# A change to a kernel

A Trainium2 kernel in raw Bass. Each change is traced through the code before it is run; then its result is given, and at the end why.

## The inputs

From the reference program:

~~~python
kernel_name = 'mk_gnn_preln_d4_gnn_r64_c431f0'
~~~

The reference program's inputs, by name, type and shape:

~~~text
x: float32 [50000, 128]
src: int32 [25000]
dst: int32 [25000]
edge_attr_128: float32 [25000, 128]
L0_gnn_W1: float32 [128, 128]
L0_gnn_b1: float32 [128]
L0_gnn_W2: float32 [128, 128]
L0_gnn_b2: float32 [128]
L0_gnn_gamma: float32 [128]
L0_gnn_beta: float32 [128]
L1_gnn_Wl1: float32 [128, 512]
L1_gnn_Wr1: float32 [128, 512]
L1_gnn_att1: float32 [4, 128]
L1_gnn_b1: float32 [128]
L1_gnn_g1: float32 [128]
L1_gnn_be1: float32 [128]
L1_gnn_Wl2: float32 [128, 512]
L1_gnn_Wr2: float32 [128, 512]
L1_gnn_att2: float32 [4, 128]
L1_gnn_b2: float32 [128]
L1_gnn_g2: float32 [128]
L1_gnn_be2: float32 [128]
L2_gnn_W_n: float32 [4, 128, 64]
L2_gnn_a_src: float32 [4, 64]
L2_gnn_a_dst: float32 [4, 64]
L2_gnn_mlp_W1: float32 [256, 256]
L2_gnn_mlp_b1: float32 [256]
L2_gnn_mlp_W2: float32 [256, 128]
L2_gnn_mlp_b2: float32 [128]
~~~

## The kernel

This version passes the check below. Parts that the changes do not touch are left out, as marked.

~~~python
import numpy as np
from contextlib import ExitStack
import concourse.bass as bass
from concourse import mybir
F32 = mybir.dt.float32
I32 = mybir.dt.int32
ALU = mybir.AluOpType
ACT = mybir.ActivationFunctionType
AX = mybir.AxisListType
P = 128
D = 128
H = 4
SUB = 4
TILE = P * SUB
K = 7
# ... lines 16 to 28 left out
class Phase:
    def __init__(self, nc, name):
        self.nc, self.name, self.stack, self.used = nc, name, ExitStack(), []
# ... lines 32 to 34 left out
    def __exit__(self, *error):
        if error[0] is None:
# ... lines 37 to 44 left out
    def ps(self, name, shape, dt=F32):
        return self.stack.enter_context(self.nc.psum_tensor(self.name + name, shape, dt))
# ... lines 47 to 50 left out
    def sbs(self, name, shape, dt=F32, n=K):
        return [self.sb(f"{name}{k}", shape, dt) for k in range(n)]
# ... lines 53 to 63 left out
    nt, flat = g.NTE, g.EP // P
    with Phase(nc, "prepare_indices_") as m:
        idx = g.idx
        nxt = m.sb("nxt", [P, nt, SUB], I32)
        dstf, nxtf, same, lastf = (m.sb(n, [P, nt, SUB]) for n in ("dstf", "nxtf", "same", "lastf"))
        rowi = m.sb("rowi", [P, 3, flat], I32)
        rowf = m.sb("rowf", [P, 3, flat])
        keep = m.sb("keep", [P, 2, flat])
        loaded, loaded_rows, steps = m.sem("loaded"), m.sem("loaded_rows"), m.sem("steps")
        idx_made, keep_made, stored = m.sem("idx_made"), m.sem("keep_made"), m.sem("stored")
        with nc.Block() as block:
            @block.sync
            def _(sp):
                tiles = lambda x: x.rearrange("t p s -> p t s")
                with nc.allow_non_contiguous_dma("four indices a run"):
                    sp.dma_start(idx[:, :, 0:4], tiles(g.src_t)).then_inc(loaded, 16)
                    sp.dma_start(idx[:, :, 4:8], tiles(g.dst_t)).then_inc(loaded, 16)
                    sp.dma_start(nxt[:, :, :], tiles(g.nxt_t)).then_inc(loaded, 16)
                for j, row in enumerate((g.dst_r, g.prev_r, g.next_r)):
                    sp.dma_start(rowi[:, j, :], row.rearrange("o (p j) -> (o p) j", p=P)).then_inc(loaded_rows, 16)
                sp.wait_ge(keep_made, 1)
                sp.dma_start(g.KEEP.rearrange("o (p j) -> (o p) j", p=P), keep[:, 0, :]).then_inc(stored, 16)
                sp.dma_start(g.KEEPN.rearrange("o (p j) -> (o p) j", p=P), keep[:, 1, :]).then_inc(stored, 16)
                sp.wait_ge(idx_made, 1)
                sp.dma_start(g.IDX.rearrange("t p s -> p t s"), idx[:, :, :]).then_inc(stored, 16)
                sp.wait_ge(stored, 3 * 16)
            @block.vector
            def _(dve):
                count = [0]
                def step(instruction):
                    count[0] += 1
                    instruction.then_inc(steps, 1)
                    dve.wait_ge(steps, count[0])
                dve.wait_ge(loaded_rows, 3 * 16)
                step(dve.tensor_copy(rowf[:, :, :], rowi[:, :, :]))
                dve.tensor_tensor(keep[:, 0, :], rowf[:, 0, :], rowf[:, 1, :], ALU.is_equal)
                dve.tensor_tensor(keep[:, 1, :], rowf[:, 0, :], rowf[:, 2, :], ALU.is_equal).then_inc(keep_made, 1)
                dve.wait_ge(loaded, 3 * 16)
                dve.tensor_copy(dstf[:, :, :], idx[:, :, 4:8])
                dve.memset(idx[:, :, 12:16], 0)
                step(dve.tensor_copy(nxtf[:, :, :], nxt[:, :, :]))
                step(dve.tensor_tensor(same[:, :, :], dstf[:, :, :], nxtf[:, :, :], ALU.is_equal))
                step(dve.scalar_tensor_tensor(out=lastf[:, :, :], in0=same[:, :, :], scalar=float(g.NP), in1=dstf[:, :, :],
                                              op0=ALU.mult, op1=ALU.add))
                dve.tensor_copy(idx[:, :, 8:12], lastf[:, :, :]).then_inc(idx_made, 1)
def wait_alone(eng, sem, value, own):
    eng.wait_ge(sem, value)
    eng.sem_inc(own, 1)
def gather(pool, out, table, index):
    return pool.indirect_dma_start(out=out, out_offset=None, in_=table,
                                   in_offset=bass.IndirectOffsetOnAxis(ap=index, axis=0))
def scatter_last(pool, table, index, rows, bound):
    return pool.indirect_dma_start(out=table, out_offset=bass.IndirectOffsetOnAxis(ap=index, axis=0),
                                   in_=rows, in_offset=None, bounds_check=bound, oob_is_err=False)
def make_identity(pool, ident, made, cleared):
    pool.memset(ident[:, :], 0.0).then_inc(cleared, 1)
    pool.wait_ge(cleared, 1)
# ... lines 121 to 127 stand in the diff
        self.stats_done, self.own, self.mv_done = (m.sem(f"{name}_{n}") for n in ("stats_done", "own", "mv_done"))
        self.std_done, self.rstd_done, self.shift_done = (m.sem(f"{name}_{n}") for n in ("std_done", "rstd_done", "shift_done"))
    def take_stats(self, dve, x, k):
        for a in range(SUB):
            last = dve.bn_stats(out=self.stats[k][:, a, :], in_=x[:, a, :])
        last.then_inc(self.stats_done, 1)
    def moments(self, dve, k, done):
        dve.wait_ge(self.stats_done, done)
        dve.sem_inc(self.own, 1)
        for a in range(SUB):
            last = dve.bn_aggr(out=self.mv[k][:, a, :], in_=self.stats[k][:, a, :])
        last.then_inc(self.mv_done, 1)
    def root(self, act, k, done, eps):
        act.wait_ge(self.mv_done, done)
        act.activation(self.std[k][:, :], self.mv[k][:, :, 1], ACT.Sqrt, bias=eps[:, :]).then_inc(self.std_done, 1)
    def scales(self, dve, k, done):
        self.invert(dve, k, done)
# ... lines 145 to 154 stand in the diff
            last = act.activation(out[:, a, :], x[:, a, :], func,
                                  bias=self.shift[k][:, a:a + 1], scale=self.rstd[k][:, a:a + 1])
        return last
def past(eng, sem, value):
    if not isinstance(value, int) or value > 0:
        eng.wait_ge(sem, value)
def pipeline(eng, bodies, tiles, steps):
    def at(t, i, first):
        for lag, step in steps:
            k = t - lag
            if 0 <= k < tiles:
                step(k, i)
            elif k < 0 and not first:
                step(tiles + k, i - 1)
    for t in range(tiles):
        at(t, 0, True)
    if bodies > 1:
        with eng.Fori(1, bodies) as i:
            for t in range(tiles):
                at(t, i, False)
    for t in range(tiles, tiles + max(lag for lag, _ in steps)):
        at(t, bodies - 1, True)
def slot(k):
    return 2 if k == K - 1 else k % 2
def slot_before(k, i):
    earlier = [j for j in range(k) if slot(j) == slot(k)]
    if earlier:
        return earlier[-1], i
    return max(j for j in range(K) if slot(j) == slot(k)), i - 1
def rows_freed(eng, scattered, start, k, i):
    kb, ib = slot_before(k, i)
    if not isinstance(ib, int) or ib >= 0:
        eng.wait_ge(scattered[kb], (ib + 1) * 64 + start)
def slot_uses(k, i):
    return i if slot(k) == 2 else i * (K // 2) + k // 2
def slot_tiles(slot):
    return (K + 1 - slot) // 2
def run_bodies(eng, nb, body):
    with eng.Fori(0, nb) as i:
        body(i)
def turns(k, i):
    return i * (NB // RING) + k // RING
def node_stream(sp, nb, load, freed, store, lag):
    def load_next(k, i):
        if k < NB - RING or not isinstance(i, int) or i < nb - 1:
            freed(k, i)
            load((k + RING) % NB, i + (k + RING) // NB)
    for k in range(RING):
        load(k, 0)
    for t in range(NB):
        load_next(t, 0)
        if t >= lag:
            store(t - lag, 0)
    if nb > 2:
        with sp.Fori(1, nb - 1) as i:
            for t in range(NB):
                load_next(t, i)
# ... lines 212 to 216 left out
def gine_edges(nc, g):
    nb = g.NTE // K
    fills = g.NP // (TILE * K)
    with Phase(nc, "gine_edges_") as m:
        ident, eps, zero = m.sb("ident", [P, P]), m.sb("eps", [P, 1]), m.sb("zero", [P, K * TILE])
        idx = m.sbs("idx", [P, 16], I32)
        hs, ea, msg = m.sbs("hs", [P, SUB, D]), m.sbs("ea", [P, SUB, D]), m.sbs("msg", [P, SUB, D])
        keep, msgT, sumT, rows = (m.sbs(n, [P, TILE]) for n in ("keep", "msgT", "sumT", "rows"))
        turned = [m.ps(f"turned{j}", [P, TILE]) for j in range(2)]
        back = [m.ps(f"back{j}", [P, TILE]) for j in range(2)]
        norm = Norm(m, "norm")
# ... lines 228 to 234 left out
        with nc.Block() as block:
# ... lines 236 to 279 left out
            def _(dve):
# ... lines 281 to 284 left out
                def moments(k, i):
                    dve.wait_ge(hs_in[k], i * 64 + (64 + hs0))
                    norm.take_stats(dve, hs[k], k)
                    norm.moments(dve, k, i * K + k + 1)
                def scan(k, i):
                    n = i * K + k
                    dve.wait_ge(msgT_made, n + 1)
                    past(dve, scanned, n)
                    dve.tensor_tensor_scan(sumT[k][:, :], keep[k][:, :], msgT[k][:, :],
                                           sumT[k - 1][:, TILE - 1:TILE], ALU.mult, ALU.add).then_inc(scanned, 1)
                def add(k, i):
                    norm.scales(dve, k, i * K + k + 1)
                    dve.wait_ge(h_made, i * K + k + 1)
                    dve.wait_ge(tile_in[k], (i + 1) * 32)
                    dve.tensor_tensor(msg[k][:, :, :], hs[k][:, :, :], ea[k][:, :, :], ALU.add).then_inc(msg_made, 1)
                pipeline(dve, nb, K, [(0, moments), (1, scan), (0, add)])
            @block.tensor
            def _(pe):
                pe.wait_ge(ident_made, 1)
                def turn(k, i):
                    n = i * K + k
                    pe.wait_ge(msg_made, n + 1)
                    past(pe, msgT_made, n - 1 if k else n)
                    for s in range(SUB):
                        last = pe.transpose(turned[k % 2][:, s * P:(s + 1) * P], msg[k][:, s, :], ident[:, :])
                    last.then_inc(msgT_psum, 1)
                def turn_back(k, i):
                    n = i * K + k
                    pe.wait_ge(scanned, n + 1)
                    past(pe, rows_made, n - 1 if k else n)
                    for s in range(SUB):
                        last = pe.transpose(back[k % 2][:, s * P:(s + 1) * P], sumT[k][:, s * P:(s + 1) * P], ident[:, :])
                    last.then_inc(back_psum, 1)
                pipeline(pe, nb, K, [(1, turn_back), (0, turn)])
            @block.scalar
            def _(act):
                act.wait_ge(eps_set, 1)
                def normalize(k, i):
                    act.wait_ge(norm.shift_done, i * K + k + 1)
                    norm.apply(act, hs[k], hs[k], k, ACT.Relu).then_inc(h_made, 1)
                def copy_turned(k, i):
                    act.wait_ge(msgT_psum, i * K + k + 1)
                    act.activation(msgT[k][:, :], turned[k % 2][:, :], ACT.Relu).then_inc(msgT_made, 1)
                def copy_back(k, i):
                    act.wait_ge(back_psum, i * K + k + 1)
                    past(act, agg_out[k], i * 64 + agg0)
                    act.activation(rows[k][:, :], back[k % 2][:, :], ACT.Copy).then_inc(rows_made, 1)
                pipeline(act, nb, K, [
                    (0, lambda k, i: norm.root(act, k, i * K + k + 1, eps)),
                    (1, copy_back), (0, normalize), (0, copy_turned)])
def gine_mlp(nc, g):
    nb = g.NTN // NB
    rows_each = g.NP // P
    flat = lambda t: t[:, :, :].rearrange("p a d -> p (a d)")
    with Phase(nc, "gine_mlp_") as m:
        ident = m.sb("ident", [P, P])
        w1, w2, b1, b2 = m.sb("w1", [D, D]), m.sb("w2", [D, D]), m.sb("b1", [D, 1]), m.sb("b2", [D, 1])
        gamma, beta, eps = m.sb("gamma", [D, 1]), m.sb("beta", [D, 1]), m.sb("eps", [P, 1])
        x, agg, h, s = (m.sbs(n, [P, SUB, D]) for n in ("x", "agg", "h", "s"))
        sT, hidT, yT = m.sbs("sT", [P, TILE]), m.sbs("hidT", [P, TILE]), m.sbs("yT", [P, TILE])
        y_stats, y_mv, y_std = m.sb("y_stats", [P, g.NTN, 6]), m.sb("y_mv", [P, 2]), m.sb("y_std", [P, 1])
# ... lines 346 to 352 stand in the diff
            m.sem(n) for n in ("h_made", "s_made", "turned_done", "sT_made", "hid_done", "hidT_made", "y_done", "yT_made", "y_measured"))
        own, steps, y_root, mv_ready = m.sem("own"), m.sem("steps"), m.sem("y_root"), m.sem("mv_ready")
        with nc.Block() as block:
            @block.sync
            def _(sp):
                def load(k, i):
                    r, n = k % RING, i * NB + k
                    sp.dma_start(x[r][:, :, :], node_rows(g.x, n)).then_inc(tile_in[r], 16)
                    sp.dma_start(agg[r][:, :, :], node_rows(g.AGG, n)).then_inc(tile_in[r], 16)
                    if k == 0 and isinstance(i, int) and i == 0:
                        for dst, src in ((w1, g.w1T), (w2, g.w2T), (b1, g.b1), (b2, g.b2), (gamma, g.gamma), (beta, g.beta)):
                            sp.dma_start(dst[:, :], src).then_inc(weights_in, 16)
                    if k == 6 and isinstance(i, int) and i == 0:
                        sp.wait_ge(self_made, 1)
                        sp.dma_start(g.POS.rearrange("(p j) w -> p j w", p=P), self_row[:, :, :]).then_inc(self_out, 16)
                def freed(k, i):
                    sp.wait_ge(s_made, i * NB + k + 1)
                def store(k, i):
                    r, n = k % RING, i * NB + k
                    sp.wait_ge(yT_made, n + 1)
                    sp.dma_start(g.YT[bass.ds(n, 1), :, :].rearrange("t p j -> (t p) j"), yT[r][:, :]).then_inc(y_out[r], 16)
                node_stream(sp, nb, load, freed, store, 5)
                for r in range(RING):
                    sp.wait_ge(y_out[r], 16 * turns(r, nb))
            @block.gpsimd
            def _(pool):
                make_identity(pool, ident, ident_made, cleared)
                def add(k, i):
                    r, n = k % RING, i * NB + k
                    past(pool, turned_done, n + 1 - RING)
                    pool.wait_ge(h_made, n + 1)
                    pool.tensor_tensor(flat(s[r]), flat(h[r]), flat(agg[r]), ALU.add).then_inc(s_made, 1)
                pool.iota(self_row[:, :, :], pattern=[[1, rows_each], [0, 16]], base=0, channel_multiplier=rows_each).then_inc(self_made, 1)
                pool.iota(edge_row[:, :, :, :], pattern=[[TILE, g.NTE], [1, 2], [0, 16]], base=g.NP, channel_multiplier=SUB).then_inc(edge_made, 1)
                for n in range(g.NTN):
                    add(n % NB, n // NB)
                    if n == 0:
                        pool.wait_ge(edge_made, 1)
                        wait_alone(pool, self_out, 16, steps_own)
                    e, c = n // 2, n % 2
                    scatter_last(pool, g.POS[:, :], g.idx[:, e, 8 + c:9 + c], edge_row[:, e, c, :], g.NP - 1).then_inc(g.placed, 16)
                pool.wait_ge(g.placed, 16 * g.NTN)
            @block.vector
            def _(dve):
                dve.memset(eps[:, :], EPS).then_inc(eps_set, 1)
                dve.wait_ge(weights_in, 6 * 16)
                def take_stats(k, i):
                    r = k % RING
                    dve.wait_ge(tile_in[r], 32 * (turns(k, i) + 1))
                    norm.take_stats(dve, x[r], r)
                def copy_y(k, i):
                    r, n = k % RING, i * NB + k
                    dve.wait_ge(y_done, n + 1)
                    past(dve, y_out[r], 16 * turns(k, i))
                    dve.tensor_scalar(yT[r][:, :], y[k % 2][:, :], b2[:, :], None, ALU.add).then_inc(yT_made, 1)
                def measure_y(k, i):
                    n = i * NB + k
                    dve.wait_ge(yT_made, n + 1)
                    dve.bn_stats(out=y_stats[:, bass.ds(n, 1), :].rearrange("p t c -> p (t c)"), in_=yT[k % RING][:, :]).then_inc(y_measured, 1)
                pipeline(dve, nb, NB, [
                    (0, take_stats),
                    (9, copy_y),
                    (1, lambda k, i: norm.moments(dve, k % RING, i * NB + k + 1)),
                    (3, lambda k, i: norm.scales(dve, k % RING, i * NB + k + 1)),
# ... lines 417 to 429 left out
                dve.reciprocal(y_std[:, :], y_std[:, :]).then_inc(steps, 1)
                dve.wait_ge(steps, 1)
                dve.tensor_tensor(g.bn_scale[:, :], y_std[:, :], gamma[:, :], ALU.mult).then_inc(steps, 1)
                dve.wait_ge(steps, 2)
                dve.tensor_tensor(g.bn_shift[:, :], y_mv[:, 0:1], g.bn_scale[:, :], ALU.mult).then_inc(steps, 1)
                dve.wait_ge(steps, 3)
                dve.tensor_tensor(g.bn_shift[:, :], beta[:, :], g.bn_shift[:, :], ALU.subtract)
            @block.tensor
            def _(pe):
                pe.wait_ge(ident_made, 1)
                pe.wait_ge(weights_in, 6 * 16)
                def turn(k, i):
                    r, n = k % RING, i * NB + k
                    pe.wait_ge(s_made, n + 1)
                    past(pe, sT_made, n - 1)
                    for a in range(SUB):
                        last = pe.transpose(turned[k % 2][:, a * P:(a + 1) * P], s[r][:, a, :], ident[:, :])
                    last.then_inc(turned_done, 1)
                def first(k, i):
                    n = i * NB + k
                    pe.wait_ge(sT_made, n + 1)
                    past(pe, hidT_made, n - 1)
                    pe.matmul(hid[k % 2][:, :], w1[:, :], sT[k % RING][:, :], start=True, stop=True).then_inc(hid_done, 1)
                def second(k, i):
                    n = i * NB + k
                    pe.wait_ge(hidT_made, n + 1)
                    past(pe, yT_made, n - 1)
                    pe.matmul(y[k % 2][:, :], w2[:, :], hidT[k % RING][:, :], start=True, stop=True).then_inc(y_done, 1)
                pipeline(pe, nb, NB, [(0, turn), (1, first), (2, second)])
            @block.scalar
            def _(act):
                act.wait_ge(eps_set, 1)
                act.wait_ge(weights_in, 6 * 16)
                def normalize(k, i):
                    r, n = k % RING, i * NB + k
                    act.wait_ge(norm.shift_done, n + 1)
                    past(act, s_made, n + 1 - RING)
                    norm.apply(act, h[r], x[r], r, ACT.Relu).then_inc(h_made, 1)
                def copy_turned(k, i):
                    n = i * NB + k
                    act.wait_ge(turned_done, n + 1)
                    past(act, hid_done, n + 1 - RING)
                    act.activation(sT[k % RING][:, :], turned[k % 2][:, :], ACT.Copy).then_inc(sT_made, 1)
                def hidden(k, i):
                    n = i * NB + k
                    act.wait_ge(hid_done, n + 1)
                    past(act, y_done, n + 1 - RING)
                    act.activation(hidT[k % RING][:, :], hid[k % 2][:, :], ACT.Relu, bias=b1[:, :]).then_inc(hidT_made, 1)
                pipeline(act, nb, NB, [
                    (0, lambda k, i: norm.root(act, k % RING, i * NB + k + 1, eps)),
                    (2, normalize), (4, copy_turned), (6, hidden)])
                act.wait_ge(mv_ready, 1)
                act.activation(y_std[:, :], y_mv[:, 1:2], ACT.Sqrt, bias=eps[:, :]).then_inc(y_root, 1)
def gine_finish(nc, g):
    nb = g.NTN // NB
    with Phase(nc, "gine_finish_") as m:
        ident, eps = m.sb("ident", [P, P]), m.sb("eps", [P, 1])
        x, yT, bT = m.sbs("x", [P, SUB, D]), m.sbs("yT", [P, TILE]), m.sbs("bT", [P, TILE])
        x1, h1, x1_beta = (m.sbs(n, [P, SUB, D]) for n in ("x1", "h1", "x1_beta"))
# ... lines 489 to 495 stand in the diff
        with nc.Block() as block:
            @block.sync
            def _(sp):
                for a in range(SUB):
                    broadcast_rows(sp, beta[:, a, :], g.conv_norms[1][2], beta_in)
                def load(k, i):
                    r, n = k % RING, i * NB + k
                    sp.dma_start(x[r][:, :, :], node_rows(g.x, n)).then_inc(tile_in[r], 16)
                    sp.dma_start(yT[r][:, :], g.YT[bass.ds(n, 1), :, :].rearrange("t p j -> (t p) j")).then_inc(tile_in[r], 16)
                def freed(k, i):
                    sp.wait_ge(x1_made, i * NB + k + 1)
                def store(k, i):
                    r, n = k % RING, i * NB + k
                    sp.wait_ge(h1_made, n + 1)
                    sp.wait_ge(shifted_made, n + 1)
                    sp.dma_start(node_rows(g.X, n), x1_beta[r][:, :, :]).then_inc(out[r], 16)
                    sp.dma_start(node_rows(g.H, n), h1[r][:, :, :]).then_inc(out[r], 16)
                node_stream(sp, nb, load, freed, store, 4)
                for r in range(RING):
                    sp.wait_ge(out[r], 32 * turns(r, nb))
            @block.gpsimd
            def _(pool):
                make_identity(pool, ident, ident_made, cleared)
                pool.wait_ge(beta_in, 16 * SUB)
                def add_beta(k, i):
                    r, n = k % RING, i * NB + k
                    wait_alone(pool, x1_made, n + 1, own)
                    past(pool, out[r], 32 * turns(k, i))
                    pool.tensor_tensor(x1_beta[r][:, :, :], x1[r][:, :, :], beta[:, :, :], ALU.add).then_inc(shifted_made, 1)
                pool.iota(edge_row[:, :, :, :], pattern=[[TILE, g.NTE], [1, 2], [0, 16]], base=g.NP + 2, channel_multiplier=SUB).then_inc(edge_made, 1)
                for n in range(g.NTN):
                    add_beta(n % NB, n // NB)
                    if n == 0:
                        wait_alone(pool, edge_made, 1, own)
                    e, s = n // 2, n % 2
                    scatter_last(pool, g.POS[:, :], g.idx[:, e, 10 + s:11 + s], edge_row[:, e, s, :], g.NP - 1).then_inc(g.placed, 16)
                pool.wait_ge(g.placed, 32 * g.NTN)
            @block.tensor
            def _(pe):
                pe.wait_ge(ident_made, 1)
                def turn(k, i):
                    r, n = k % RING, i * NB + k
                    pe.wait_ge(bT_made, n + 1)
                    past(pe, x1_made, n + 1 - RING)
                    for a in range(SUB):
                        last = pe.transpose(rows[r][:, a, :], bT[r][:, a * P:(a + 1) * P], ident[:, :])
                    last.then_inc(rows_done, 1)
                pipeline(pe, nb, NB, [(0, turn)])
            @block.vector
            def _(dve):
                dve.memset(eps[:, :], EPS).then_inc(eps_set, 1)
                def add(k, i):
                    r = k % RING
                    dve.wait_ge(rows_done, i * NB + k + 1)
                    past(dve, out[r], 32 * turns(k, i))
                    dve.tensor_tensor(x1[r][:, :, :], rows[r][:, :, :], x[r][:, :, :], ALU.add).then_inc(x1_made, 1)
                def take_stats(k, i):
                    dve.wait_ge(x1_made, i * NB + k + 1)
                    norm.take_stats(dve, x1[k % RING], k % RING)
                pipeline(dve, nb, NB, [
                    (0, add),
                    (1, lambda k, i: norm.moments(dve, k % RING, i * NB + k + 1)),
                    (3, lambda k, i: norm.scales(dve, k % RING, i * NB + k + 1)),
                    (0, take_stats)])
            @block.scalar
            def _(act):
# ... lines 562 to 567 left out
                def normalize(k, i):
                    r = k % RING
                    act.wait_ge(norm.shift_done, i * NB + k + 1)
                    past(act, out[r], 32 * turns(k, i))
                    norm.apply(act, h1[r], x1[r], r, ACT.Relu).then_inc(h1_made, 1)
                pipeline(act, nb, NB, [
                    (0, batch_norm),
                    (3, lambda k, i: norm.root(act, k % RING, i * NB + k + 1, eps)),
                    (5, normalize)])
def conv_logits(nc, g, layer):
    nb = g.NTE // K
    with Phase(nc, f"conv_logits{layer}_") as m:
        ident, wr, att = m.sb("ident", [P, P]), m.sb("wr", [D, H * D]), m.sb("att", [D, H, 32])
        mean = m.sb("mean", [D, H])
        idx = m.sbs("idx", [P, 16], I32)
        hs, hd, hdT = m.sbs("hs", [P, SUB, D]), m.sbs("hd", [P, SUB, D]), m.sbs("hdT", [P, TILE], n=3)
        sloped, leaky = m.sbs("sloped", [P, TILE], n=2 * H), m.sbs("leaky", [P, TILE], n=2 * H)
        logit = [m.sbs(f"logit{j}_", [P, TILE], n=3) for j in range(2)]
        hsT_ps, hdT_ps = m.ps("hsT_ps", [P, TILE]), m.ps("hdT_ps", [P, TILE])
        z = [m.ps(f"z{h}", [P, TILE]) for h in range(H)]
        dots = [m.ps(f"dots{j}", [P, TILE]) for j in range(2)]
# ... lines 589 to 733 left out
def edge_softmax(nc, g, layer, self_loops, share):
    J = g.EP // CH
    with Phase(nc, f"edge_softmax{layer}_") as m:
# ... lines 737 to 744 left out
        row, col = m.ps("row", [1, P]), m.ps("col", [P, 1])
# ... lines 746 to 750 left out
        with nc.Block() as block:
# ... lines 752 to 766 left out
            def _(dve):
# ... lines 768 to 820 left out
                step(dve.reciprocal(total[:, :], total[:, :]))
# ... lines 822 to 847 left out
def conv_aggregate(nc, g, layer):
    nb = g.NTE // K
    with Phase(nc, f"conv_aggregate{layer}_") as m:
        ident = m.sb("ident", [P, P])
        idx = m.sbs("idx", [P, 16], I32)
        alphaT, keep = m.sbs("alphaT", [H, TILE]), m.sbs("keep", [P, TILE])
        alpha, diff = m.sbs("alpha", [P, SUB * H], n=3), m.sbs("diff", [P, TILE], n=3)
        part, sumT, rows = m.sbs("part", [P, SUB, D], n=3), m.sbs("sumT", [P, TILE], n=3), m.sbs("rows", [P, TILE])
        y = [m.ps(f"y{s}", [P, H * D]) for s in range(SUB)]
        alpha_ps, partT, back = m.ps("alpha_ps", [P, SUB * H]), m.ps("partT", [P, TILE]), m.ps("back", [P, TILE])
# ... lines 858 to 931 left out
                    past(act, y_done, SUB * (n - 1))
                    act.activation(diff[slot(k)][:, :], g.diffT[:, bass.ds(n * TILE, TILE)], ACT.Copy).then_inc(diff_copied, 1)
                def copy_rows(k, i):
                    act.wait_ge(back_done, i * K + k + 1)
                    past(act, agg_out[k], i * 64 + agg0)
                    act.activation(rows[k][:, :], back[:, :], ACT.Copy).then_inc(rows_made, 1)
                pipeline(act, nb, K, [(0, copy_alpha), (0, copy_diff), (4, copy_rows)])
            @block.vector
            def _(dve):
                for j in range(3):
                    dve.memset(sumT[j][:, TILE - 1:TILE], 0.0).then_inc(tail_set, 1)
                dve.wait_ge(tail_set, 3)
                def weigh(k, i):
                    n = i * K + k
                    dve.wait_ge(alpha_made, n + 1)
                    past(dve, partT_done, n - 1)
                    for pair in range(2):
                        for h in range(H):
                            if h:
                                dve.wait_ge(part_step, (H - 1) * (2 * n + pair) + h)
                            for s in (2 * pair, 2 * pair + 1):
                                if h == 0:
                                    dve.wait_ge(y_done, SUB * n + s + 1)
                                a = alpha[slot(k)][:, s * H + h:s * H + h + 1]
                                yh, out = y[s][:, h * D:(h + 1) * D], part[slot(k)][:, s, :]
                                if h == 0:
                                    last = dve.tensor_scalar(out, yh, a, None, ALU.mult)
                                else:
                                    last = dve.scalar_tensor_tensor(out=out, in0=yh, scalar=a, in1=out, op0=ALU.mult, op1=ALU.add)
                            last.then_inc(part_made if h == H - 1 else part_step, 1)
                def scan(k, i):
                    n = i * K + k
                    dve.wait_ge(partT_done, n + 1)
                    past(dve, scanned, n)
                    past(dve, back_done, n - 1)
                    before = sumT[slot(k - 1 if k else K - 1)]
                    dve.tensor_tensor_scan(sumT[slot(k)][:, :], keep[k][:, :], partT[:, :], before[:, TILE - 1:TILE],
                                           ALU.mult, ALU.add).then_inc(scanned, 1)
                pipeline(dve, nb, K, [(3, scan), (1, weigh)])
def conv_nodes(nc, g, layer, final):
    nb = g.NTN // NB
    bias_in, gamma_in, beta_in = g.conv_norms[layer]
    flat = lambda t: t[:, :, :].rearrange("p a d -> p (a d)")
    at = lambda step: lambda n: step(n % NB, n // NB)
    with Phase(nc, f"conv_nodes{layer}_") as m:
        ident, eps = m.sb("ident", [P, P]), m.sb("eps", [P, 1])
        gamma, beta = m.sb("gamma", [P, D]), None if final else m.sb("beta", [P, TILE])
        bias, bias_mean, ones = m.sb("bias", [1, TILE]), m.sb("bias_mean", [1, 1]), m.sb("ones", [1, P])
        h, agg = m.sbs("h", [P, SUB, D]), m.sbs("agg", [P, SUB, D])
        x = m.sbs("x", [P, SUB, D]) if final else None
        hT = m.sbs("hT", [P, TILE], n=2)
        base, scaled, res = (m.sbs(n, [P, SUB, D]) for n in ("base", "scaled", "res"))
        squares = m.sbs("squares", [P, SUB, D])
        power, std, rstd = (m.sbs(n, [P, SUB]) for n in ("power", "std", "rstd"))
        h_out = m.sbs("h_out", [P, SUB, D]) if final else res
        x_out, b2 = (m.sbs("x_out", [P, SUB, D]), m.sb("b2", [P, TILE])) if final else (None, None)
        pos = None if final else m.sb("pos", [P, g.NTE, 2, 16], I32)
# ... lines 989 to 995 stand in the diff
        squared, std_made, rstd_made = (m.sem(n) for n in ("squared", "std_made", "rstd_made"))
        scaled_made, sum_made, all_made = (m.sem(n) for n in ("scaled_made", "sum_made", "all_made"))
        own = m.sem("own")
        n_in, n_out = (48, 32) if final else (32, 16)
        n_weights = 1 + 2 * SUB
        with nc.Block() as block:
            @block.sync
            def _(sp):
                broadcast_rows(sp, gamma[:, :], gamma_in, weights_in)
                for a in range(SUB):
                    if not final:
                        broadcast_rows(sp, beta[:, a * D:(a + 1) * D], beta_in, weights_in)
                    else:
                        broadcast_rows(sp, b2[:, a * D:(a + 1) * D], g.mb2, weights_in)
                    sp.dma_start(bias[:, a * D:(a + 1) * D], bias_in).then_inc(weights_in, 16)
                def load(k, i):
                    r, n = k % RING, i * NB + k
                    sp.dma_start(h[r][:, :, :], node_rows(g.H, n)).then_inc(tile_in[r], 16)
                    sp.dma_start(agg[r][:, :, :], node_rows(g.AGG, n)).then_inc(tile_in[r], 16)
                    if final:
                        sp.dma_start(x[r][:, :, :], node_rows(g.X, n)).then_inc(tile_in[r], 16)
                def freed(k, i):
                    sp.wait_ge(base_made, i * NB + k + 1)
                    sp.wait_ge(o_done, i * NB + k + 1)
                def store(k, i):
                    r, n = k % RING, i * NB + k
                    sp.wait_ge(all_made, n + 1)
                    sp.dma_start(node_rows(g.H, n), h_out[r][:, :, :]).then_inc(out[r], 16)
                    if final:
                        sp.wait_ge(x_made, n + 1)
                        sp.dma_start(node_rows(g.X, n), x_out[r][:, :, :]).then_inc(out[r], 16)
                node_stream(sp, nb, load, freed, store, 8 if final else 5)
                for r in range(RING):
                    sp.wait_ge(out[r], n_out * turns(r, nb))
            @block.gpsimd
            def _(pool):
                make_identity(pool, ident, ident_made, cleared)
                pool.wait_ge(weights_in, 16 * n_weights)
                def make_base(k, i):
                    r, n = k % RING, i * NB + k
                    past(pool, sum_made, n + 1 - RING)
                    wait_alone(pool, tile_in[r], n_in * (turns(k, i) + 1), own)
                    pool.tensor_tensor(flat(base[r]), flat(h[r]), flat(x[r]) if final else beta[:, :], ALU.add).then_inc(base_made, 1)
                def add_base(k, i):
                    r, n = k % RING, i * NB + k
                    pool.wait_ge(scaled_made, n + 1)
                    pool.wait_ge(base_made, n + 1)
                    past(pool, all_made, n + 1 - RING)
                    past(pool, x_made, n + 1 - RING)
                    pool.tensor_tensor(flat(res[r]), flat(scaled[r]), flat(base[r]), ALU.add).then_inc(sum_made, 1)
                def add_bias(k, i):
                    r, n = k % RING, i * NB + k
                    pool.wait_ge(sum_made, n + 1)
                    past(pool, out[r], n_out * turns(k, i))
                    pool.tensor_tensor(flat(x_out[r]), flat(res[r]), b2[:, :], ALU.add).then_inc(x_made, 1)
                if final:
                    sweep(g.NTN, [(lag, at(step)) for lag, step in [(0, make_base), (3, add_base), (4, add_bias)]])
# ... lines 1053 to 1084 left out
            def _(dve):
# ... lines 1086 to 1098 left out
                def invert(k, i):
                    dve.wait_ge(std_made, i * NB + k + 1)
                    dve.reciprocal(rstd[k % RING][:, :], std[k % RING][:, :]).then_inc(rstd_made, 1)
                def scale(k, i):
                    r, n = k % RING, i * NB + k
                    dve.wait_ge(rstd_made, n + 1)
                    past(dve, sum_made if final else all_made, n + 1 - RING)
                    for a in range(SUB):
                        last = dve.scalar_tensor_tensor(out=scaled[r][:, a, :], in0=o_ps[n % 4][:, a, :], scalar=rstd[r][:, a:a + 1],
# ... lines 1108 to 1114 left out
                def last_stats(k, i):
                    dve.wait_ge(sum_made, i * NB + k + 1)
                    last_norm.take_stats(dve, res[k % RING], k % RING)
                steps = [(0, copy_turned), (2, invert), (2, scale)]
                if final:
                    steps += [
                        (4, last_stats),
                        (4, lambda k, i: last_norm.moments(dve, k % RING, i * NB + k + 1)),
                        (5, lambda k, i: last_norm.invert(dve, k % RING, i * NB + k + 1)),
                        (5, lambda k, i: last_norm.shifts(dve, k % RING, i * NB + k + 1))]
# ... lines 1125 to 1128 left out
            def _(act):
# ... lines 1130 to 1137 left out
                def root(k, i):
# ... lines 1139 to 1141 left out
                    act.activation(std[r][:, :], power[r][:, :], ACT.Sqrt, bias=eps[:, :], scale=1.0 / D).then_inc(std_made, 1)
# ... lines 1143 to 1147 left out
                def last_normalize(k, i):
                    r, n = k % RING, i * NB + k
                    act.wait_ge(last_norm.shift_done, n + 1)
                    past(act, out[r], n_out * turns(k, i))
                    last_norm.apply(act, h_out[r], res[r], r, ACT.Relu).then_inc(all_made, 1)
                steps = [(1, square), (1, root)]
                if final:
                    steps += [
                        (5, lambda k, i: last_norm.root(act, k % RING, i * NB + k + 1, eps)),
# ... lines 1157 to 1168 left out
def gat_logits(nc, g):
    N, M = g.NTE, g.NTN
    flat = lambda t: t[:, :, :].rearrange("p a d -> p (a d)")
    with Phase(nc, "gat_logits_") as m:
# ... lines 1173 to 1175 left out
        hs, hd, hdT = m.sbs("hs", [P, SUB, D]), m.sbs("hd", [P, SUB, D]), m.sbs("hdT", [P, TILE], n=2)
        sloped, logit = m.sbs("sloped", [H, TILE], n=2), m.sbs("logit", [H, TILE], n=2)
        x, x3, h4, total = (m.sbs(n, [P, SUB, D], n=4) for n in ("x", "x3", "h4", "total"))
        hsT_ps, hdT_ps = ([m.ps(f"{n}{j}", [P, TILE]) for j in range(2)] for n in ("hsT_ps", "hdT_ps"))
        e_ps, c_ps = [m.ps(f"e_ps{j}", [H, TILE]) for j in range(2)], m.ps("c_ps", [P, D])
        norm = Norm(m, "norm")
# ... lines 1182 to 1189 left out
        with nc.Block() as block:
# ... lines 1191 to 1252 left out
            def _(act):
# ... lines 1254 to 1262 left out
                def normalize(d):
                    act.wait_ge(norm.shift_done, d + 1)
                    past(act, h4_out[d % 4], 16 * (d // 4))
                    past(act, total_made, d - 3)
                    norm.apply(act, h4[d % 4], x3[d % 4], d % 7, ACT.Relu).then_inc(h4_made, 1)
                for t in range(M + 5):
                    if t % 2 == 0:
                        lane(t // 2, N, [(0, copy_dst), (1, slope)])
                    lane(t, M, [(1, lambda d: norm.root(act, d % 7, d + 1, eps)), (3, normalize)])
            @block.vector
            def _(dve):
# ... lines 1274 to 1300 left out
                def take_stats(d):
                    dve.wait_ge(x3_made, d + 1)
                    norm.take_stats(dve, x3[d % 4], d % 7)
# ... lines 1304 to 1307 left out
                dense = [(4, add_h4), (0, add), (1, lambda d: norm.moments(dve, d % 7, d + 1)), (0, take_stats),
                         (2, lambda d: norm.scales(dve, d % 7, d + 1))]
# ... lines 1310 to 1313 left out
def gat_aggregate(nc, g):
    N = g.NTE
    flat = lambda t: t[:, :, :].rearrange("p a d -> p (a d)")
    with Phase(nc, "gat_aggregate_") as m:
        ident, eps = m.sb("ident", [P, P]), m.sb("eps", [P, 1])
        w1, w2, b1 = m.sb("w1", [P, 2, HID]), m.sb("w2", [P, 2, D]), m.sb("b1", [P, 2])
        alphaT, keep = m.sbs("alphaT", [H, TILE], n=4), m.sbs("keep", [P, TILE], n=4)
        alpha, part, sumT = m.sbs("alpha", [P, SUB * H], n=3), m.sbs("part", [P, SUB, HID], n=2), m.sbs("sumT", [P, 2, TILE], n=3)
        headsT, hidT = m.sbs("headsT", [P, 2, TILE], n=2), m.sbs("hidT", [P, 2, TILE], n=2)
        xd, x3, h4, base = m.sbs("xd", [P, SUB, D], n=7), m.sbs("x3", [P, SUB, D], n=4), m.sbs("h4", [P, SUB, D], n=4), m.sbs("base", [P, SUB, D], n=3)
        pos = m.sb("pos", [P, N, SUB // 2, 16], I32)
        y = [m.ps(f"y{j}", [P, 2, HID]) for j in range(2)]
        partT, hid = ([m.ps(f"{n}{j}", [P, TILE]) for j in range(2)] for n in ("partT", "hid"))
        o, alpha_ps = m.ps("o", [P, SUB, D]), m.ps("alpha_ps", [P, SUB * H])
        norm = Norm(m, "norm")
# ... lines 1329 to 1336 left out
        with nc.Block() as block:
# ... lines 1338 to 1410 left out
            def _(act):
# ... lines 1412 to 1426 left out
                def normalize(n):
                    act.wait_ge(norm.shift_done, n + 1)
                    past(act, h4_out[n % 4], 16 * (n // 4))
                    past(act, base_made, n - 3)
                    norm.apply(act, h4[n % 4], x3[n % 4], n % 7, ACT.Relu).then_inc(h4_made, 1)
                sweep(N, [(0, copy_alpha), (2, relu_heads), (3, hidden), (5, lambda n: norm.root(act, n % 7, n + 1, eps)), (6, normalize)])
            @block.vector
            def _(dve):
# ... lines 1435 to 1459 left out
                def take_stats(n):
                    dve.wait_ge(x3_made, n + 1)
                    norm.take_stats(dve, x3[n % 4], n % 7)
# ... lines 1463 to 1466 left out
                sweep(N, [(2, scan), (1, weigh), (5, lambda n: norm.moments(dve, n % 7, n + 1)), (4, add), (7, add_h4),
                          (5, lambda n: norm.scales(dve, n % 7, n + 1)), (4, take_stats)])
def mean_edges(nc, g):
    N = g.NTE
    table, col = g.H4, 12
    with Phase(nc, "mean_edges_") as m:
        hs, sumT, rows = m.sbs("hs", [P, SUB, D], n=7), m.sbs("sumT", [P, TILE], n=3), m.sbs("rows", [P, SUB, D], n=7)
        keep, base = m.sbs("keep", [P, TILE], n=4), m.sbs("base", [P, SUB, D], n=6)
        two, counts, half = m.sb("two", [1, TILE]), m.sbs("counts", [1, TILE], n=2), m.sbs("half", [P, SUB], n=2)
        turned, back, counts_ps = ([m.ps(f"{n}{j}", [P, TILE]) for j in range(2)] for n in ("turned", "back", "counts_ps"))
# ... lines 1477 to 1482 left out
        with nc.Block() as block:
# ... lines 1484 to 1527 left out
            def _(dve):
# ... lines 1529 to 1542 left out
                def finish(n):
                    dve.wait_ge(counted, n + 1)
                    dve.reciprocal(half[n % 2][:, :], counts_ps[n % 2][:, 0:SUB]).then_inc(half_made, 1)
# ... lines 1546 to 1556 left out
        before = self.counted.get(id(sems), 0)
# ... lines 1558 to 1623 left out
    before, after = np.append(np.int32(-1), dst[:-1]), np.append(dst[1:], np.int32(-1))
# ... lines 1625 to 1655 left out
~~~

## The check

Each version is built for the chip and then run in the instruction-level simulator with its race detector on. The run must end, and the outputs must be finite and agree with the reference within bounds. A version can fail by a data race, a semaphore race, a deadlock, NaN or inf, wrong values, a read of memory that it has not written, or a refusal by the build. The simulator fills memory that was never written with NaN and refuses most reads of bytes that still belong to an earlier tile. The race detector takes semaphore waits and drains, with what follows from them, as order. Queue order serves between TensorE's matmuls and transposes, except in the row-tile case below; on another engine it does not order a compute instruction's write after an earlier compute instruction's read, whatever the distance. It also counts as data races, when nothing orders them, two engines on one PSUM bank and 32-partition quadrant, reads included; two matmuls from different row tiles of one tiling mode into one bank and quadrant; and two Pool instructions in which different Q7 cores both read or both write the same 16 partitions, the cores being counted from each operand's start partition. A wait on an engine's compute instruction covers its earlier compute instructions. Most reads of SBUF or PSUM bytes last written under another tensor's name are refused, padding included.

## Change 1, to the kernel above

~~~diff
--- before.py
+++ after.py
@@ -121,7 +121,8 @@
     pool.affine_select(out=ident[:, :], in_=ident[:, :], compare_op=ALU.not_equal, fill=1.0, base=0,
                        pattern=[[-1, P]], channel_multiplier=1).then_inc(made, 1)
 class Norm:
-    def __init__(self, m, name):
+    def __init__(self, m, name, apart=False):
+        self.inverse = m.ps(f"{name}_inverse", [P, TILE]) if apart else None
         self.stats, self.mv = m.sbs(f"{name}_stats", [P, SUB, 6]), m.sbs(f"{name}_mv", [P, SUB, 2])
         self.std, self.rstd = m.sbs(f"{name}_std", [P, SUB]), m.sbs(f"{name}_rstd", [P, SUB])
         self.shift = m.sbs(f"{name}_shift", [P, SUB])
@@ -145,10 +146,13 @@
         self.shifts(dve, k, done)
     def invert(self, dve, k, done):
         dve.wait_ge(self.std_done, done)
+        if self.inverse is not None:
+            dve.reciprocal(self.inverse[:, k * SUB:(k + 1) * SUB], self.std[k][:, :])
         dve.reciprocal(self.rstd[k][:, :], self.std[k][:, :]).then_inc(self.rstd_done, 1)
     def shifts(self, dve, k, done):
         dve.wait_ge(self.rstd_done, done)
-        dve.scalar_tensor_tensor(out=self.shift[k][:, :], in0=self.mv[k][:, :, 0], scalar=-1.0, in1=self.rstd[k][:, :],
+        rstd = self.rstd[k][:, :] if self.inverse is None else self.inverse[:, k * SUB:(k + 1) * SUB]
+        dve.scalar_tensor_tensor(out=self.shift[k][:, :], in0=self.mv[k][:, :, 0], scalar=-1.0, in1=rstd,
                                  op0=ALU.mult, op1=ALU.mult).then_inc(self.shift_done, 1)
     def apply(self, act, out, x, k, func):
         for a in range(SUB):
@@ -346,7 +350,7 @@
         turned, hid, y = ([m.ps(f"{n}{j}", [P, TILE]) for j in range(2)] for n in ("turned", "hid", "y"))
         self_row, edge_row = m.sb("self_row", [P, rows_each, 16], I32), m.sb("edge_row", [P, g.NTE, 2, 16], I32)
         self_made, edge_made, self_out, steps_own = (m.sem(n) for n in ("self_made", "edge_made", "self_out", "steps_own"))
-        norm = Norm(m, "norm")
+        norm = Norm(m, "norm", apart=True)
         tile_in, y_out = m.sems("tile_in"), m.sems("y_out")
         cleared, ident_made, weights_in, eps_set = (m.sem(n) for n in ("cleared", "ident_made", "weights_in", "eps_set"))
         h_made, s_made, turned_done, sT_made, hid_done, hidT_made, y_done, yT_made, y_measured = (
@@ -489,7 +493,7 @@
         beta, beta_in, shifted_made, own = m.sb("beta", [P, SUB, D]), m.sem("beta_in"), m.sem("shifted_made"), m.sem("own")
         rows = [m.ps(f"rows{j}", [P, SUB, D]) for j in range(RING)]
         edge_row, edge_made = m.sb("edge_row", [P, g.NTE, 2, 16], I32), m.sem("edge_made")
-        norm = Norm(m, "norm")
+        norm = Norm(m, "norm", apart=True)
         tile_in, out = m.sems("tile_in"), m.sems("out")
         cleared, ident_made, eps_set = (m.sem(n) for n in ("cleared", "ident_made", "eps_set"))
         bT_made, rows_done, x1_made, h1_made = (m.sem(n) for n in ("bT_made", "rows_done", "x1_made", "h1_made"))
@@ -989,7 +993,7 @@
         x_made, pos_copied = m.sem("x_made"), m.sem("pos_copied")
         turned = [m.ps(f"turned{j}", [P, TILE]) for j in range(2)]
         o_ps = [m.ps(f"o_ps{j}", [P, SUB, D]) for j in range(4)]
-        last_norm = Norm(m, "last_norm") if final else None
+        last_norm = Norm(m, "last_norm", apart=True) if final else None
         tile_in, out = m.sems("tile_in"), m.sems("out")
         cleared, ident_made, set_once, weights_in, bias_step = (m.sem(n) for n in ("cleared", "ident_made", "set_once", "weights_in", "bias_step"))
         turned_done, hT_made, o_done, base_made = (m.sem(n) for n in ("turned_done", "hT_made", "o_done", "base_made"))
~~~

### Trace

1. The diff, hunk by hunk.
- Hunk 1: `Norm.__init__` gains `apart`; when set, it allocates the PSUM tensor `inverse`, `[P, TILE]` fp32.
- Hunk 2: `invert` adds a `dve.reciprocal` from `std[k]` into `inverse[:, k*SUB:(k+1)*SUB]`, with no increment, ahead of the existing one. `shifts` takes `in1` from that slice in place of `rstd[k]`.
- Hunk 3: `gine_mlp` sets `apart=True`, beside `turned`, `hid`, `y`.
- Hunk 4: `gine_finish` sets `apart=True`, beside `rows[0..RING-1]`.
- Hunk 5: `conv_nodes` sets `apart=True` for `last_norm` when `final`, beside `turned` and `o_ps`.

2. Size of `inverse`. `TILE = P * SUB` = 512 fp32 = 2048 bytes per partition. The Trainium skill, "PSUM — Partial Sum Buffer", gives 8 banks of 2 KiB per partition, 16384 bytes in all. So `inverse` takes one whole bank. All its neighbours in the three phases are also whole banks (`[P, TILE]` or `[P, SUB, D]`), so it shares a bank with nothing.

3. Does PSUM hold it in `gine_mlp`? `turned`, `hid`, `y` are two tensors each: 6 × 2048 = 12288 bytes. With `inverse` the total is 14336 of 16384. It fits.

4. Does it fit in the final `conv_nodes`? `turned` has 2 banks and `o_ps` has 4, and `inverse` makes 7: 14336 bytes. The allocation lines of this phase are printed in full, from the `with Phase` line through the diff context, and show no other `m.ps`. One bank stays free.

5. Does it fit in `gine_finish`? `rows = [m.ps(f"rows{j}", [P, SUB, D]) for j in range(RING)]` takes RING banks, and `inverse` adds one. The definition of `RING` is left out (lines 16 to 28), but the printed lines bound it. `x[r]` is indexed with `r = k % RING`, and `x = m.sbs("x", ...)` has the default `n=K` = 7 entries. `sp.wait_ge(out[r], ...)` runs `for r in range(RING)`, and `load(k, 0)` runs `for k in range(RING)` and touches `x[RING-1]`. Hence RING ≤ 7. The worst case is 7 × 2048 + 2048 = 16384 bytes, exactly the size of PSUM and not above it. The passing code fills all eight banks elsewhere: `conv_logits` has 1 + 1 + 4 + 2 = 8 full tensors of `[P, TILE]`. A total of 16384 bytes is therefore allocatable.

6. Do the slices stay in bounds? The callers pass `k % RING`, a Python integer from the unrolled `for t in range(tiles)`, also inside `Fori`. Slot 0 gives columns 0:4, slot 3 gives 12:16, and slot 6 gives 24:28 of 512. These are static, disjoint and 16 bytes apart, so each starts on a 4-byte multiple. The shape `[P, 4]` equals that of `std[k]` and `shift[k]`.

7. Is the new write legal? The output is fp32 in PSUM from VectorE. The same PSUM page allows VectorE writes there with 4-byte dtypes. The input `std[k]` is in SBUF, behind the unchanged `dve.wait_ge(self.std_done, done)`, which now stands before both reciprocals. The read of ScalarE's `std[k]` is ordered.

8. Is the new read legal? `scalar_tensor_tensor` has `in0=self.mv[k][:, :, 0]` in SBUF, the immediate `-1.0`, and `in1` in PSUM. The page limits a VectorE instruction to one tensor input from PSUM, and this one has exactly one. `conv_aggregate` has the mirrored form, with `in0=yh` in PSUM. Both operands start at partition 0.

9. Who writes the slice before its first read? For tile 0 in `gine_mlp`, `scales` calls `invert(dve, 0, 1)`: wait `std_done >= 1`, write `inverse[:, 0:4]`, write `rstd[0]`, and `rstd_done` becomes 1. Then `shifts` waits `rstd_done >= 1` and reads columns 0:4. The first reciprocal carries no increment, so the question is whether the wait reaches it. The check states that a wait on an engine's compute instruction covers its earlier compute instructions, and the increment sits on the compute instruction directly after. The read covers exactly the four columns just written under the name `inverse`. In `conv_nodes` the steps `(5, invert)` and `(5, shifts)` run in that order with the same `k` and `done`, so the same wait serves.

10. Is the overwrite of a slot ordered after the previous read? Tile n writes the slice that `shifts` of tile n − RING read. Queue order does not order a write after a read on VectorE, so a wait is needed. `shifts(n−RING)` is followed in the queue by `invert(n−RING+1)`, whose second reciprocal raises `rstd_done` to n−RING+2. `shifts(n−RING+1)` waits for that value, which covers every earlier VectorE instruction, `shifts(n−RING)` among them. With RING = 7: tile 7 rewrites columns 0:4, and the wait `rstd_done >= 2` in tile 1 already covered `shifts(0)`. Tile 13 rewrites 24:28, and the wait `rstd_done >= 8` in tile 7 covered `shifts(6)`. The argument needs RING ≥ 2, so that the wait precedes `invert(n)`. The value is unseen; `rstd[k]` had the same reader and the same distance before the change. The last tiles in the tail loop follow the same pairing. The write-after-write on the slice is covered by the same wait.

11. Can the next write of `std[k]` by ScalarE overtake the added read? `root` of tile n+RING writes `std[k]`. Whatever ordered it after the old reciprocal rests on a wait on that instruction or a later VectorE one, and the added reciprocal is earlier than both, so it is covered too.

12. Is there a bank conflict? Only VectorE names `inverse`: `apply` still uses `scale=self.rstd[k][:, a:a + 1]` from SBUF, and no matmul targets it. By step 2 no other tensor lies in that bank. Two engines never meet there.

13. Neighbours on VectorE. In front of the added reciprocal stand, depending on the phase, `moments` or `scale`; behind it is the old reciprocal. They share only the read of `std[k]`. No semaphore count changes: `rstd_done` and `shift_done` still rise once per tile, so every wait keeps its meaning and no cycle appears.

14. Earlier owners of the bank. In the final `conv_nodes` the bank was used by a previous phase under another name. The body of `Phase.__exit__` is left out. The new tensor is first touched after `std_done >= 1`, deep in the phase, like the other per-phase PSUM tensors, and it is written before it is read.

15. Values. `inverse` holds the fp32 reciprocal of the same `std[k]` as `rstd[k]`, so `shift = -mean * rstd` is unchanged. The phases with `apart=False` take the old path line for line.

16. Weighing. No fault was followed to a failure. The riskiest new access is the read of `inverse` in `shifts`, closed by `dve.wait_ge(self.rstd_done, done)`. Next is the PSUM total of `gine_finish`, at most 16384 bytes by step 5. A refusal by the build is the remaining possibility. The version is expected to pass.

Verdict before the run: it passes the check (chance of passing: 86 in 100).

### Result

The version passed the check. It also gave the right result on a Trainium2 chip.

## Why change 1 passed

A near version failed with a data race:

~~~text
PsumBankConflict: PSUM bank conflict (core 0): DVE WRITE(gine_mlp_norm_mv) and the earlier Activation READ(gine_mlp_norm_mv) both use PSUM bank 6, partitions 0-31, and nothing orders them: the earlier instruction is Activation instruction #344 and engine DVE is only synchronized with Activation instructions through #343.
Prior Instruction I-3670 : ACT Activation wait:S[gine_mlp_norm_mv_done]>=1 out=[dt.float32@gine_mlp_norm_std0_set:[[4, 128], [1, 4]]] in=[dt.float32@gine_mlp_norm_mv_set+1:[[56, 128], [2, 4]], dt.float32@gine_mlp_eps_set:[[1, 128], [1, 1]], 1, 0] func=ActivationFunctionType.Sqrt  update:S[gine_mlp_norm_std_done]++1
[cut]
~~~

From that version to this one:

~~~diff
--- before.py
+++ after.py
@@ -123,10 +123,6 @@
 class Norm:
     def __init__(self, m, name, apart=False):
-        self.stats = m.sbs(f"{name}_stats", [P, SUB, 6])
-        if apart:
-            mv = m.ps(f"{name}_mv", [P, K, SUB, 2])
-            self.mv = [mv[:, k, :, :] for k in range(K)]
-        else:
-            self.mv = m.sbs(f"{name}_mv", [P, SUB, 2])
+        self.inverse = m.ps(f"{name}_inverse", [P, TILE]) if apart else None
+        self.stats, self.mv = m.sbs(f"{name}_stats", [P, SUB, 6]), m.sbs(f"{name}_mv", [P, SUB, 2])
         self.std, self.rstd = m.sbs(f"{name}_std", [P, SUB]), m.sbs(f"{name}_rstd", [P, SUB])
         self.shift = m.sbs(f"{name}_shift", [P, SUB])
@@ -151,8 +147,11 @@
     def invert(self, dve, k, done):
         dve.wait_ge(self.std_done, done)
+        if self.inverse is not None:
+            dve.reciprocal(self.inverse[:, k * SUB:(k + 1) * SUB], self.std[k][:, :])
         dve.reciprocal(self.rstd[k][:, :], self.std[k][:, :]).then_inc(self.rstd_done, 1)
     def shifts(self, dve, k, done):
         dve.wait_ge(self.rstd_done, done)
-        dve.scalar_tensor_tensor(out=self.shift[k][:, :], in0=self.mv[k][:, :, 0], scalar=-1.0, in1=self.rstd[k][:, :],
+        rstd = self.rstd[k][:, :] if self.inverse is None else self.inverse[:, k * SUB:(k + 1) * SUB]
+        dve.scalar_tensor_tensor(out=self.shift[k][:, :], in0=self.mv[k][:, :, 0], scalar=-1.0, in1=rstd,
                                  op0=ALU.mult, op1=ALU.mult).then_inc(self.shift_done, 1)
     def apply(self, act, out, x, k, func):
~~~

The danger was the new PSUM tensor: two engines may not use one bank and 32-partition quadrant without an order, even at different columns. The check states this rule, and the Trainium skill, "PSUM — Partial Sum Buffer", agrees with the message on it. `inverse` is `[P, TILE]` fp32, one full 2048-byte bank, and only VectorE names it. It is written in `invert` and read in `shifts` behind `dve.wait_ge(self.rstd_done, done)`, whose increment follows the added reciprocal. ScalarE keeps `scale=self.rstd[k][:, a:a + 1]` and `self.mv[k][:, :, 1]` in SBUF.

The near version placed `mv` in PSUM as `[P, K, SUB, 2]`: 7 × 4 × 2 = 56 elements, the step of 56 in the message. It lay in bank 6, after the six banks of `turned`, `hid`, `y`. I-3670 is `root` of tile 0 (`mv_done>=1`), reading that bank. The VectorE write is likely `bn_aggr` in `moments` of tile 1: at lag 1 it is issued before `scales` of tile 0 at lag 3, which holds the wait `std_done >= 1`.

`moments` and `root` stand unchanged in the passing kernel. There `mv` is a list of separate SBUF tensors, so the two accesses touch different bytes and no bank rule applies. This version also ran correctly on a chip; no chip run of the near version is shown.

The trace in hindsight. Step 12 decided it: only VectorE names `inverse`, in a bank of its own. Step 9 closed the read.

Step 13 is false in part: "`moments` or `scale`". In the printed `conv_nodes` list `last_norm.moments` precedes `last_norm.invert`; `scale` is three entries earlier.

The sums hold: 12288, 14336, and at most 16384 bytes.

Steps 5 and 10 rested on the unprinted `RING`, and step 14 on the left-out `Phase.__exit__`. Step 11 named no wait; in `gine_mlp` one is `act.wait_ge(self.mv_done, done)` in `root`.

The pass settles that `gine_finish` fits in PSUM and that the builder accepts the PSUM output of `reciprocal` and the PSUM `in1`.

To carry over. When a change puts a small per-tile buffer into PSUM, list every engine that names that bank. One engine alone needs its own waits or explicit drains, from write to read and from read to the next overwrite, as with the waits in steps 9 and 10; a second engine needs an order for the whole bank and quadrant, since slots at different columns no longer keep them apart.
